# A change to a kernel

A Trainium2 kernel in raw Bass. Each change is traced through the code before it is run; then its result is given, and at the end why.

## The inputs

The reference program's inputs, by name, type and shape:

~~~text
L0_attn_normalized_resid_pre: float32 [16, 512, 128]
L0_attn_Qs: float32 [16, 128, 64]
L0_attn_Qbs: float32 [16, 64]
L0_attn_Ks: float32 [16, 128, 64]
L0_attn_Kbs: float32 [16, 64]
L0_attn_Vs: float32 [16, 128, 64]
L0_attn_Vbs: float32 [16, 64]
L0_attn_O: float32 [16, 64, 128]
L0_attn_Ob: float32 [128]
L0_ffn_w_gate: float32 [352, 128]
L0_ffn_w_up: float32 [352, 128]
L0_ffn_w_down: float32 [128, 352]
~~~

## The kernel

This version passes the check below. Parts that the changes do not touch are left out, as marked.

~~~python
import concourse.bass as bass
from concourse import mybir
from contextlib import ExitStack
def preln_block_kernel(nc, x, wq, bq, wk, bk, wv, bv, wo, bo, w_gate, w_up, w_down, out):
    f32, f32r, i32 = mybir.dt.float32, mybir.dt.float32r, mybir.dt.int32
    bf16 = mybir.dt.bfloat16
    ALU, ACT, AX = mybir.AluOpType, mybir.ActivationFunctionType, mybir.AxisListType
    NB, SEQ, D = x.shape
    NH, _, DH = wq.shape
    NI = w_gate.shape[0]
    P = 128
    NT = SEQ // P
    NPAIR = NH // 2
    HEADS, PAIRS, GROUPS, TILES = NB * NH, NB * NPAIR, NB * NH // 4, NB * NT
    ICH = [(a, min(P, NI - a)) for a in range(0, NI, P)]
    BLK = 16
    XBLK, HBLK = D // BLK, NI // BLK
    EPS, MASKED = 1e-5, -1e30
    ROUND = 1.5 * 2 ** 22
    SHRINK = 1 - 2.0 ** -22
    EXPONENT = 0x7F800000
    S_CHUNKS = [[(3, 0, 512)], [(2, 0, 384), (0, 384, 128)], [(1, 0, 256)]]
    T_CHUNKS = [[(0, 0, 512)], [(1, 0, 384), (3, 384, 128)], [(2, 0, 256)]]
    CHUNK_AT, CHUNK_LEN = [0, 512, 1024], [512, 512, 256]
    P_AT = {j: CHUNK_AT[c] + o for c, ch in enumerate(T_CHUNKS) for j, o, _ in ch}
    PLEN = sum(CHUNK_LEN)
    FIN, OPROJ, ZT, PV, SCORE, MAXT, MAXS, PROJ = 22, 23, 24, 25, 26, 30, 31, 33
    VPROJ, XT, XNORM, XSTAT, LOAD = 34, 35, 36, 37, 39
    FSTAT, FSCALE, FQUANT, FUP, FH1, FH2, FTR, FDOWN = 7, 6, 5, 4, 3, 2, 1, 0
    PERIOD = 2 * NH
    TURNS = NB // 2 - 1
    xv = x.rearrange("b (j p) d -> b p j d", p=P)
    ov = out.rearrange("b (j p) d -> (b j) p d", p=P)
    ctx = ExitStack()
    with ctx:
        def sb(name, shape, dt=f32):
            return ctx.enter_context(nc.sbuf_tensor(name, shape, dt))
        def sem(name):
            return ctx.enter_context(nc.semaphore(name))
        wq_in = sb("wq_in", [P, NH, DH])
        wk_in = sb("wk_in", [P, NH, DH])
        wv_in = sb("wv_in", [P, NH, DH])
        bq_row = sb("bq_row", [1, NH * DH])
        bk_row = sb("bk_row", [1, NH * DH])
        bv_row = sb("bv_row", [1, NH * DH])
        wo_sb = sb("wo_sb", [P, NPAIR, D])
        bo_col = sb("bo_col", [P, 1])
        wg_in = sb("wg_in", [P, len(ICH), D])
        wu_in = sb("wu_in", [P, len(ICH), D])
        wd_in = sb("wd_in", [P, NI])
        ident = sb("ident", [P, P])
        diff = sb("diff", [P, P])
        unit0 = sb("unit0", [1, P])
        mask = sb("mask", [P, SEQ], bf16)
        half_pow = sb("half_pow", [P, NT])
        qa = sb("qa", [P, P])
        ka = sb("ka", [P, P])
        a_hi = sb("a_hi", [P, NH, P], f32r)
        a_lo = sb("a_lo", [P, NH, P], f32r)
        va_hi = sb("va_hi", [P, NH * DH], f32r)
        va_lo = sb("va_lo", [P, NH * DH], f32r)
        wgT = sb("wgT", [P, NI])
        wuT = sb("wuT", [P, NI])
        wdT = sb("wdT", [P, len(ICH), D])
        x_in = sb("x_in", [P, 2, NT, D])
        xstat = sb("xstat", [P, NT, 6])
        xmv = sb("xmv", [P, NT, 2])
        xvar = sb("xvar", [P, NT])
        xrstd = sb("xrstd", [P, NT])
# ... lines 70 to 73 left out
        q_lo = sb("q_lo", [P, 8, SEQ], f32r)
        v1 = sb("v1", [P, 2, NT, NH, DH + 1])
        rowmax = sb("rowmax", [P, 2, 4 * NT])
        negmax = sb("negmax", [4 * NT, 2, P], f32r)
# ... lines 78 to 90 left out
        xqT = sb("xqT", [P, P])
        th = sb("th", [P, NI])
        ha = sb("ha", [P, NI])
        hh = sb("hh", [P, NI])
        hq = sb("hq", [P, NI])
        hqT = sb("hqT", [P, len(ICH), P])
        y_out = sb("y_out", [P, 2, D])
        q_max = sb("q_max", [P, HBLK])
        q_scale = sb("q_scale", [P, HBLK])
        q_rec = sb("q_rec", [P, HBLK])
        q_y = sb("q_y", [P, NI])
        q_e = sb("q_e", [P, NI])
        bank = [ctx.enter_context(nc.psum_tensor(f"bank{i}", [P, 512], f32)) for i in range(8)]
        s_bank, t_bank = bank[0:2], bank[2:4]
        aux, zb, acc = bank[4:6], bank[6], bank[7]
        passed = sem("passed")
        ld_w, ld_f = sem("ld_w"), sem("ld_f")
        consts_set, diff_set = sem("consts_set"), sem("diff_set")
        dve_set = sem("dve_set")
        prep_pe, prep_act, prep_dve = sem("prep_pe"), sem("prep_act"), sem("prep_dve")
        wquant = sem("wquant")
        x_loaded, x_stats, x_rstd, x_normed = sem("x_loaded"), sem("x_stats"), sem("x_rstd"), sem("x_normed")
        xt_done, xhi_done, xlo_done = sem("xt_done"), sem("xhi_done"), sem("xlo_done")
        v_done, v_taken = sem("v_done"), sem("v_taken")
        proj_done, qhi_done, qlo_done = sem("proj_done"), sem("qhi_done"), sem("qlo_done")
        s_done = [sem(f"s_done{c}") for c in range(3)]
        s_maxed = [sem(f"s_maxed{c}") for c in range(3)]
        maxt_done, neg_done, neg_placed = sem("maxt_done"), sem("neg_done"), sem("neg_placed")
        t_done = [sem(f"t_done{c}") for c in range(3)]
        exp_done = [sem(f"exp_done{c}") for c in range(3)]
        masked, pv_done, z_normed = sem("masked"), sem("pv_done"), sem("z_normed")
        zt_done, zt_taken, o_done, attn_taken = sem("zt_done"), sem("zt_taken"), sem("o_done"), sem("attn_taken")
        fin_done, x1_done = sem("fin_done"), sem("x1_done")
        f_stats, f_rstd, f_quant = sem("f_stats"), sem("f_rstd"), sem("f_quant")
        xqt_done, xqt_taken = sem("xqt_done"), sem("xqt_taken")
        gate_done, tanh_done, gate_taken = sem("gate_done"), sem("tanh_done"), sem("gate_taken")
        up_done, h_done, hquant = sem("up_done"), sem("h_done"), sem("hquant")
        ht_done, ht_taken, down_done, y_done = sem("ht_done"), sem("ht_taken"), sem("down_done"), sem("y_done")
        stored = [sem("stored0"), sem("stored1")]
        class Slot:
            def __init__(self, t, turn=None):
                self.t, self.turn = t, turn
            def due(self, lead, limit, every=1, phase=0):
                n = self.t + lead - phase
                if n % every:
                    return None
                k = n // every
                if self.turn is None and not 0 <= k < limit:
                    return None
                return k
            def n(self, k, every=1, each=1):
                if self.turn is None:
                    return each * k
                return self.turn * (each * PERIOD // every) + each * k
        def wait(eng, s, sm, k, every=1, each=1):
            if s.turn is None:
                if k > 0:
                    eng.wait_ge(sm, each * k)
            else:
                assert k > 0
                eng.wait_ge(sm, s.n(k, every, each))
        def wait_alone(eng, s, sm, k, every=1, each=1):
            wait(eng, s, sm, k, every, each)
            eng.sem_inc(passed, 1)
        def walk(eng, do):
            for t in range(-LOAD, 0):
                do(Slot(t))
            with eng.Fori(0, TURNS) as turn:
                for t in range(PERIOD):
                    do(Slot(t, turn))
            for t in range(TURNS * PERIOD, HEADS):
                do(Slot(t))
        def aux_users(s):
            users = []
            def add(kind, k, sm, every=1):
                if k is not None:
                    users.append((kind, k, sm, every))
            add("fin", s.due(FIN, NB, NH, NH - 1), x1_done, NH)
            add("xqT", s.due(FUP, TILES, 4), xqt_taken, 4)
            add("hqT", s.due(FTR, TILES, 4), ht_taken, 4)
            add("down", s.due(FDOWN, TILES, 4), y_done, 4)
            add("maxT", s.due(MAXT, GROUPS, 4, 3), neg_done, 4)
            add("xT", s.due(XT, NB, NH), xlo_done, NH)
            vc = s.due(VPROJ, NB * NH)
            if vc is not None and vc % NH < 2 * NT:
                add("v", vc // NH * 2 * NT + vc % NH, v_taken, 2)
            add("proj", s.due(PROJ, HEADS), qlo_done, 1)
            add("gate", s.due(FUP, TILES, 4), gate_taken, 4)
            add("up", s.due(FUP, TILES, 4), h_done, 4)
            add("zT", s.due(ZT, PAIRS, 2, 1), zt_taken, 2)
            return users
        aux_at, in_turn = {}, 0
# ... lines 183 to 189 left out
        assert in_turn % 2 == 0
        def aux_of(s, kind):
            return aux[aux_at[s.t, kind] % 2]
        def wait_aux_free(s, kind):
            at = aux_at[s.t, kind]
            if at < 2:
                return
            t, (_, k, sm, every) = users_seen[at - 2]
            if s.turn is None and 0 <= t < PERIOD:
                k += (TURNS - 1) * PERIOD // every
            wait(nc.tensor, s, sm, k + 1, every)
        block = ctx.enter_context(nc.Block())
        @block.sync
        def _(sp):
            sp.sem_inc(stored[0], 16)
            sp.sem_inc(stored[1], 16)
            for dst, src in ((wq_in, wq), (wk_in, wk), (wv_in, wv)):
                sp.dma_start(dst[:, :, :], src.rearrange("h d k -> d h k")).then_inc(ld_w, 16)
            for dst, src in ((bq_row, bq), (bk_row, bk), (bv_row, bv)):
                sp.dma_start(dst[:, :], src.rearrange("(o h) k -> o (h k)", o=1)).then_inc(ld_w, 16)
            sp.dma_start(wo_sb[:, :, :], wo.rearrange("(p a) k d -> (a k) p d", a=2)).then_inc(ld_w, 16)
            sp.dma_start(bo_col[:, :], bo.rearrange("(d o) -> d o", o=1)).then_inc(ld_w, 16)
            for dst, src in ((wg_in, w_gate), (wu_in, w_up)):
                for c, (a, m) in enumerate(ICH):
                    sp.dma_start(dst[0:m, c, :], src[a:a + m, :]).then_inc(ld_f, 16)
            sp.dma_start(wd_in[:, :], w_down).then_inc(ld_f, 16)
            def do(s):
                b = s.due(LOAD, NB, NH)
                if b is not None:
                    src = xv[b] if s.turn is None else xv[s.n(b, NH) & (NB - 1)]
                    wait_alone(sp, s, x1_done, b - 1, NH)
                    sp.dma_start(x_in[:, b % 2, :, :], src).then_inc(x_loaded, 16)
                g = s.due(MAXT, GROUPS, 4, 3)
                if g is not None:
                    wait_alone(sp, s, neg_done, g + 1, 4)
                    wait(sp, s, qlo_done, 4 * g + 4, 1)
                    at = 4 * (g % 2)
                    sp.dma_start(q_lo[0:1, at:at + 4, :].bitcast(f32),
                                 negmax[:, g % 2, :].bitcast(f32)).then_inc(neg_placed, 16)
                f = s.due(FDOWN, TILES, 4)
                if f is not None:
                    dst = ov[f] if s.turn is None else ov[s.n(f, 4)]
                    wait_alone(sp, s, y_done, f + 1, 4)
                    sp.dma_start(dst, y_out[:, f % 2, :]).then_inc(stored[f % 2], 16)
            walk(sp, do)
            sp.wait_ge(stored[0], 16 * (TILES // 2 + 1))
            sp.wait_ge(stored[1], 16 * (TILES // 2 + 1))
        @block.gpsimd
        def _(pool):
            nc.gpsimd.memset(ident[:, :], 1.0)
            nc.gpsimd.memset(half_pow[:, :], -0.5)
            nc.gpsimd.memset(unit0[:, :], 0.0)
            nc.gpsimd.memset(mask[:, :], 0.0)
            pool.drain()
            nc.gpsimd.memset(unit0[0:1, 0:1], 1.0)
            nc.gpsimd.affine_select(ident[:, :], ident[:, :], pattern=[[-1, P]], compare_op=ALU.is_equal,
                                    fill=0.0, base=0, channel_multiplier=1)
            nc.gpsimd.affine_select(mask[:, SEQ - P:SEQ], mask[:, SEQ - P:SEQ], pattern=[[-1, P]],
                                    compare_op=ALU.is_ge, fill=MASKED, base=0, channel_multiplier=1)
            pool.drain()
            nc.gpsimd.tensor_copy(diff[:, :], ident[:, :])
            pool.drain()
            nc.gpsimd.memset(diff[0:1, :], -1.0)
            pool.drain()
            nc.gpsimd.memset(diff[:, 0:1], 0.0)
            pool.drain()
            pool.sem_inc(consts_set, 1)
            def do(s):
                h = s.due(SCORE, HEADS)
                b = s.due(XSTAT, NB, NH)
                f = s.due(FSTAT, TILES, 4)
                if b is not None:
                    wait_alone(pool, s, x_stats, b + 1, NH)
                    nc.gpsimd.tensor_scalar(xvar[:, :], xmv[:, :, 1], EPS, None, ALU.add)
                    pool.drain()
                    nc.gpsimd.tensor_tensor(xrstd[:, :], xvar[:, :], half_pow[:, :], ALU.pow).then_inc(x_rstd, 1)
                if f is not None:
                    wait_alone(pool, s, f_stats, f + 1, 4)
                    nc.gpsimd.tensor_scalar(fvar[:, :], fmv[:, 1:2], EPS, None, ALU.add)
                    pool.drain()
                    nc.gpsimd.tensor_tensor(frstd[:, :], fvar[:, :], half_pow[:, 0:1], ALU.pow).then_inc(f_rstd, 1)
                if h is not None:
                    for c, chunk in enumerate(T_CHUNKS):
                        wait_alone(pool, s, exp_done[c], h + 1)
                        for j, _, _ in chunk:
                            blk = probs[:, h % 2, P_AT[j]:P_AT[j] + P]
                            last = nc.gpsimd.affine_select(blk, blk, pattern=[[1, P]], compare_op=ALU.is_ge,
                                                           fill=0.0, base=0, channel_multiplier=-1)
                    last.then_inc(masked, 1)
            walk(pool, do)
        @block.scalar
        def _(act):
            for p in range(NPAIR):
                act.wait_ge(prep_pe, 2 * p + 1)
                nc.scalar.activation(qa[:, :], s_bank[0][:, 0:P], ACT.Copy, scale=DH ** -0.5).then_inc(prep_act, 1)
                act.wait_ge(prep_pe, 2 * p + 2)
                nc.scalar.activation(a_hi[:, 2 * p, :], t_bank[0][:, 0:P], ACT.Copy)
                nc.scalar.activation(a_hi[:, 2 * p + 1, :], t_bank[1][:, 0:P], ACT.Copy).then_inc(prep_act, 1)
            for n in range(2):
                act.wait_ge(prep_pe, 2 * NPAIR + n + 1)
                nc.scalar.activation(va_hi[:, 512 * n:512 * n + 512], s_bank[n][:, :],
                                     ACT.Copy).then_inc(prep_act, 1)
            act.wait_ge(prep_pe, 2 * NPAIR + 3)
            nc.scalar.activation(wgT[:, :], t_bank[0][:, 0:NI], ACT.Copy)
            nc.scalar.activation(wuT[:, :], t_bank[1][:, 0:NI], ACT.Copy)
            for c, (a, m) in enumerate(ICH):
                last = nc.scalar.activation(wdT[0:m, c, :], acc[0:m, P * c:P * c + P], ACT.Copy)
            last.then_inc(prep_act, 1)
            def do(s):
                fd, ft = s.due(FUP, TILES, 4), s.due(FTR, TILES, 4)
                h = s.due(SCORE, HEADS)
                def exp(c):
                    if h is None:
                        return
                    wait(act, s, t_done[c], h + 1)
                    if c == 0:
                        wait(act, s, pv_done, h - 1)
                    at, m = CHUNK_AT[c], CHUNK_LEN[c]
                    nc.scalar.activation(probs[:, h % 2, at:at + m], t_bank[(3 * h + c) % 2][:, 0:m],
                                         ACT.Exp).then_inc(exp_done[c], 1)
                b = s.due(OPROJ, NB, NH, NH - 1)
                if fd is not None:
                    wait(act, s, xqt_done, fd + 1, 4)
                    wait(act, s, up_done, fd, 4)
                    nc.scalar.activation(xqT[:, :], aux_of(s, "xqT")[:, 0:P], ACT.Copy).then_inc(xqt_taken, 1)
                if ft is not None:
                    wait(act, s, ht_done, ft + 1, 4)
                    wait(act, s, down_done, ft, 4)
                    nc.scalar.activation(hqT[:, 0:2, :], aux_of(s, "hqT")[:, 0:2 * P], ACT.Copy)
                    m = ICH[2][1]
                    nc.scalar.activation(hqT[0:m, 2, :], aux_of(s, "hqT")[0:m, 2 * P:3 * P], ACT.Copy).then_inc(ht_taken, 1)
                exp(0)
                g = s.due(MAXT, GROUPS, 4, 3)
                if g is not None:
                    wait(act, s, maxt_done, g + 1, 4)
                    wait(act, s, neg_placed, g - 1, 4, 16)
                    nc.scalar.activation(negmax[:, g % 2, :], aux_of(s, "maxT")[0:4 * NT, 0:P], ACT.Copy,
                                         scale=-1.0).then_inc(neg_done, 1)
                xb = s.due(XT, NB, NH)
                if xb is not None:
                    wait(act, s, xt_done, xb + 1, NH)
                    wait(act, s, t_done[2], NH * (xb - 1))
                    nc.scalar.activation(x_hi[:, xb % 2, :], aux_of(s, "xT")[:, :], ACT.Copy).then_inc(xhi_done, 1)
                vc = s.due(VPROJ, NB * NH)
                if vc is not None and vc % NH < 2 * NT:
                    vb, c = vc // NH, vc % NH
                    wait(act, s, v_done, 2 * NT * vb + c + 1, 2)
                    if c == 0:
                        wait(act, s, pv_done, NH * (vb - 1))
                    j, n = c // 2, c % 2
                    nc.scalar.activation(v1[:, vb % 2, j, NH // 2 * n:NH // 2 * (n + 1), 0:DH],
                                         aux_of(s, "v")[:, :].rearrange("p (h k) -> p h k", k=DH),
                                         ACT.Copy).then_inc(v_taken, 1)
                hp = s.due(PROJ, HEADS)
                if hp is not None:
                    wait(act, s, proj_done, hp + 1)
                    wait(act, s, t_done[2], hp - 7)
                    nc.scalar.activation(q_hi[:, hp % 8, :], aux_of(s, "proj")[:, :], ACT.Copy).then_inc(qhi_done, 1)
                exp(1)
                if fd is not None:
                    wait(act, s, gate_done, fd + 1, 4)
                    wait(act, s, gate_taken, fd, 4)
                    nc.scalar.activation(th[:, :], aux_of(s, "gate")[:, 0:NI], ACT.Tanh, scale=0.5).then_inc(tanh_done, 1)
                exp(2)
                p = s.due(ZT, PAIRS, 2, 1)
                if p is not None:
                    wait(act, s, zt_done, p + 1, 2)
                    wait(act, s, o_done, p - 1, 2)
                    nc.scalar.activation(zT[:, p % 2, :], aux_of(s, "zT")[:, :], ACT.Copy).then_inc(zt_taken, 1)
                if b is not None:
                    wait(act, s, o_done, NPAIR * (b + 1), 2)
                    wait(act, s, fin_done, b, NH)
                    nc.scalar.activation(attnT[:, :], acc[:, :], ACT.Identity,
                                         bias=bo_col[:, 0:1]).then_inc(attn_taken, 1)
            walk(act, do)
        @block.vector
        def _(dve):
            def blocks(ap):
                return ap.rearrange("p (n k) -> p n k", k=BLK)
            def over_block(ap, m, nb):
                return ap.rearrange("p (n o) -> p n o", o=1).to_broadcast([m, nb, BLK])
            def fp4_scale(src, m, nb):
                nc.vector.tensor_reduce(q_max[0:m, 0:nb], blocks(src), AX.X, ALU.max, apply_absolute_value=True)
                dve.drain()
                nc.vector.tensor_scalar(q_scale[0:m, 0:nb], q_max[0:m, 0:nb], 1.0 / 6.0, 1e-12, ALU.mult, ALU.max)
                dve.drain()
                nc.vector.reciprocal(q_rec[0:m, 0:nb], q_scale[0:m, 0:nb])
                dve.drain()
            def fp4_units(src, m, nb):
                n = nb * BLK
                y, e = q_y[0:m, 0:n], q_e[0:m, 0:n]
                nc.vector.scalar_tensor_tensor(blocks(y), blocks(src), SHRINK,
                                               over_block(q_rec[0:m, 0:nb], m, nb), ALU.mult, ALU.mult)
                dve.drain()
                nc.vector.tensor_scalar(e.bitcast(i32), y.bitcast(i32), EXPONENT, None, ALU.bitwise_and)
                dve.drain()
                nc.vector.tensor_scalar(e, e, 1.0, None, ALU.max)
                dve.drain()
            def fp4_round(dst, m, nb):
                n = nb * BLK
                y, e = q_y[0:m, 0:n], q_e[0:m, 0:n]
                nc.vector.scalar_tensor_tensor(y, e, ROUND, y, ALU.mult, ALU.add)
                dve.drain()
                nc.vector.scalar_tensor_tensor(y, e, -ROUND, y, ALU.mult, ALU.add)
                dve.drain()
                return nc.vector.tensor_tensor(blocks(dst), blocks(y), over_block(q_scale[0:m, 0:nb], m, nb),
                                               ALU.mult)
            nc.vector.memset(xn[:, :, 0:1], 1.0)
            nc.vector.memset(v1[:, 0, :, :, DH:DH + 1], 1.0)
            nc.vector.memset(v1[:, 1, :, :, DH:DH + 1], 1.0).then_inc(dve_set, 1)
            dve.wait_ge(ld_f, 16 * (2 * len(ICH) + 1))
            for w in (wg_in, wu_in):
                for c, (a, m) in enumerate(ICH):
                    fp4_scale(w[0:m, c, :], m, XBLK)
                    fp4_units(w[0:m, c, :], m, XBLK)
                    fp4_round(w[0:m, c, :], m, XBLK)
                    dve.drain()
            fp4_scale(wd_in[:, :], P, HBLK)
            fp4_units(wd_in[:, :], P, HBLK)
            fp4_round(wd_in[:, :], P, HBLK).then_inc(wquant, 1)
            for p in range(NPAIR):
                dve.wait_ge(prep_pe, 2 * p + 1)
                dve.wait_ge(prep_act, 2 * p + 1)
                nc.vector.tensor_copy(ka[:, :], s_bank[0][:, P:2 * P]).then_inc(prep_dve, 1)
                dve.wait_ge(prep_act, 2 * p + 2)
                for a in range(2):
                    last = nc.vector.tensor_tensor(a_lo[:, 2 * p + a, :], t_bank[a][:, 0:P],
                                                   a_hi[:, 2 * p + a, :].bitcast(f32), ALU.subtract)
                last.then_inc(prep_dve, 1)
            for n in range(2):
                dve.wait_ge(prep_act, 2 * NPAIR + n + 1)
                nc.vector.tensor_tensor(va_lo[:, 512 * n:512 * n + 512], s_bank[n][:, :],
                                        va_hi[:, 512 * n:512 * n + 512].bitcast(f32),
                                        ALU.subtract).then_inc(prep_dve, 1)
            def do(s):
                h = s.due(MAXS, HEADS)
                def row_max(c):
                    if h is None:
                        return
                    g = h // 4
                    if c == 0 and h % 4 == 0:
                        wait(dve, s, maxt_done, g - 1, 4)
                    wait_alone(dve, s, s_done[c], h + 1)
                    for i, at, m in S_CHUNKS[c]:
                        col = NT * (h % 4) + i
                        last = nc.vector.tensor_tensor_reduce(
                            out=junk[:, h % 2, i, 0:m], in0=s_bank[(3 * h + c) % 2][:, at:at + m],
                            in1=mask[:, SEQ - m:SEQ], scale=1.0, scalar=-3e38, op0=ALU.add, op1=ALU.max,
                            accum_out=rowmax[:, g % 2, col:col + 1])
                    last.then_inc(s_maxed[c], 1)
# ... lines 440 to 453 left out
                if b is not None:
                    wait(dve, s, fin_done, b + 1, NH)
                    nc.vector.tensor_tensor(x1[:, b % 2, :, :], aux_of(s, "fin")[:, :].rearrange("p (j d) -> p j d", d=D),
                                            x_in[:, b % 2, :, :], ALU.add).then_inc(x1_done, 1)
                f = s.due(FDOWN, TILES, 4)
                if f is not None:
                    wait(dve, s, down_done, f + 1, 4)
                    wait(dve, s, stored[f % 2], f // 2 + 1, 8, 16)
                    nc.vector.tensor_tensor(y_out[:, f % 2, :], aux_of(s, "down")[:, 0:D], x1[:, f // NT % 2, f % NT, :],
                                            ALU.add).then_inc(y_done, 1)
                row_max(1)
                fq, f1, f2 = s.due(FQUANT, TILES, 4), s.due(FH1, TILES, 4), s.due(FH2, TILES, 4)
# ... lines 466 to 470 left out
                if f2 is not None:
                    wait(dve, s, ht_done, f2, 4)
                    fp4_round(hq[:, :], P, HBLK).then_inc(hquant, 1)
                hp = s.due(PROJ, HEADS)
                if hp is not None:
                    wait(dve, s, qhi_done, hp + 1)
                    nc.vector.tensor_tensor(q_lo[:, hp % 8, :], aux_of(s, "proj")[:, :], q_hi[:, hp % 8, :].bitcast(f32),
                                            ALU.subtract).then_inc(qlo_done, 1)
                b = s.due(XT, NB, NH)
                if b is not None:
                    wait(dve, s, xhi_done, b + 1, NH)
                    nc.vector.tensor_tensor(x_lo[:, b % 2, :], aux_of(s, "xT")[:, :], x_hi[:, b % 2, :].bitcast(f32),
                                            ALU.subtract).then_inc(xlo_done, 1)
                row_max(2)
                f = s.due(FUP, TILES, 4)
# ... lines 486 to 511 left out
                if fs is not None:
                    wait(dve, s, f_rstd, fs + 1, 4)
                    nc.vector.tensor_scalar(fn[:, :], x1[:, fs // NT % 2, fs % NT, :], fmv[:, 0:1], frstd[:, 0:1],
                                            ALU.subtract, ALU.mult)
                    dve.drain()
                    fp4_scale(fn[:, :], P, XBLK)
                if fq is not None:
                    wait(dve, s, xqt_done, fq, 4)
                    fp4_round(xq[:, :], P, XBLK).then_inc(f_quant, 1)
                if f1 is not None:
                    fp4_units(hh[:, :], P, HBLK)
                f = s.due(FSTAT, TILES, 4)
                if f is not None:
                    if f % NT == 0:
                        wait(dve, s, x1_done, f // NT + 1, NH)
                    nc.vector.bn_stats(fstat[:, :], x1[:, f // NT % 2, f % NT, :])
                    dve.drain()
                    nc.vector.bn_aggr(fmv[:, :], fstat[:, :]).then_inc(f_stats, 1)
            walk(dve, do)
        @block.tensor
        def _(pe):
            def split3(dst, st, mv, first=True):
                nc.tensor.matmul(dst, st[0], mv[0], start=True, stop=False)
                nc.tensor.matmul(dst, st[0], mv[1], start=False, stop=False)
                return nc.tensor.matmul(dst, st[1], mv[0], start=False, stop=True)
            pe.wait_ge(ld_w, 16 * 8)
            pe.wait_ge(consts_set, 1)
            for p in range(NPAIR):
                if p:
                    pe.wait_ge(prep_dve, 2 * p - 1)
                for w, row, at in ((wq_in, bq_row, 0), (wk_in, bk_row, P)):
                    nc.tensor.matmul(s_bank[0][:, at:at + P], w[:, 2 * p:2 * p + 2, :], diff[:, :],
                                     start=True, stop=False)
                    last = nc.tensor.matmul(s_bank[0][:, at:at + P], row[0:1, P * p:P * p + P], unit0[0:1, :],
                                            start=False, stop=True)
                last.then_inc(prep_pe, 1)
                pe.wait_ge(prep_dve, 2 * p + 1)
                for a in range(2):
                    last = nc.tensor.matmul(t_bank[a][:, 0:P], qa[DH * a:DH * a + DH, :],
                                            ka[DH * a:DH * a + DH, :], start=True, stop=True)
                last.then_inc(prep_pe, 1)
            for n in range(2):
                nc.tensor.matmul(s_bank[n][:, :], diff[:, :], wv_in[:, NH // 2 * n:NH // 2 * (n + 1), :],
                                 start=True, stop=False)
                nc.tensor.matmul(s_bank[n][:, :], unit0[0:1, :], bv_row[0:1, 512 * n:512 * n + 512],
                                 start=False, stop=True).then_inc(prep_pe, 1)
            pe.wait_ge(prep_dve, 2 * NPAIR)
            pe.wait_ge(wquant, 1)
            for w, dst in ((wg_in, t_bank[0]), (wu_in, t_bank[1])):
                for c, (a, m) in enumerate(ICH):
                    nc.tensor.transpose(dst[:, a:a + m], w[0:m, c, :], ident[0:m, 0:m])
            for c, (a, m) in enumerate(ICH):
                last = nc.tensor.transpose(acc[0:m, P * c:P * c + P], wd_in[:, a:a + m], ident[:, :])
            last.then_inc(prep_pe, 1)
            pe.wait_ge(prep_act, 2 * NPAIR + 3)
            pe.wait_ge(prep_dve, 2 * NPAIR + 2)
            pe.wait_ge(dve_set, 1)
            def do(s):
                hs, ht, hp, hv = (s.due(n, HEADS) for n in (MAXS, SCORE, PROJ, PV))
                def max_scores(c):
                    if hs is None:
                        return
                    b = hs // NH % 2
                    if c == 0:
                        wait(pe, s, qhi_done, hs + 1)
                        wait(pe, s, s_maxed[1], hs)
                    if c == 1:
                        wait(pe, s, s_maxed[2], hs)
                    if c == 2:
                        wait(pe, s, s_maxed[0], hs + 1)
                    for i, at, m in S_CHUNKS[c]:
                        last = nc.tensor.matmul(s_bank[(3 * hs + c) % 2][:, at:at + m],
                                                q_hi[:, hs % 8, P * i:P * i + P], x_hi[:, b, 0:m],
                                                start=True, stop=True)
                    last.then_inc(s_done[c], 1)
# ... lines 587 to 604 left out
                def values(tiles):
# ... lines 606 to 610 left out
                        wait(pe, s, z_normed, hv)
                        if hv % NH == 0:
                            wait(pe, s, v_taken, 2 * NT * (hv // NH + 1), 2)
                    for i in tiles:
                        for j in range(i + 1):
                            at = P_AT[j] + P * (i - j)
                            last = nc.tensor.matmul(zb[:, (DH + 1) * i:(DH + 1) * (i + 1)],
                                                    probs[:, hv % 2, at:at + P], v1[:, b, j, hv % NH, :],
                                                    start=(j == 0), stop=(j == i))
                    if tiles[-1] == NT - 1:
                        last.then_inc(pv_done, 1)
                fd, ft, fy = s.due(FUP, TILES, 4), s.due(FTR, TILES, 4), s.due(FDOWN, TILES, 4)
                max_scores(0)
                b = s.due(FIN, NB, NH, NH - 1)
                if b is not None:
                    wait(pe, s, attn_taken, b + 1, NH)
                    wait_aux_free(s, "fin")
                    for j in range(NT):
                        last = nc.tensor.transpose(aux_of(s, "fin")[:, P * j:P * j + P], attnT[:, P * j:P * j + P], ident[:, :])
                    last.then_inc(fin_done, 1)
                scores(0)
                if fd is not None:
                    wait(pe, s, f_quant, fd + 1, 4)
                    wait_aux_free(s, "xqT")
                    nc.tensor.transpose(aux_of(s, "xqT")[:, 0:P], xq[:, :], ident[:, :]).then_inc(xqt_done, 1)
                if ft is not None:
                    wait(pe, s, hquant, ft + 1, 4)
                    wait_aux_free(s, "hqT")
                    for c, (a, m) in enumerate(ICH):
                        last = nc.tensor.transpose(aux_of(s, "hqT")[0:m, P * c:P * c + P], hq[:, a:a + m], ident[:, :])
                    last.then_inc(ht_done, 1)
                if fy is not None:
# ... lines 643 to 650 left out
                if g is not None:
                    wait(pe, s, s_maxed[1], 4 * g + 4)
                    wait(pe, s, s_maxed[2], 4 * g + 4)
                    wait_aux_free(s, "maxT")
                    nc.tensor.transpose(aux_of(s, "maxT")[0:4 * NT, 0:P], rowmax[:, g % 2, :], ident[:, :]).then_inc(maxt_done, 1)
                b = s.due(XT, NB, NH)
                if b is not None:
# ... lines 658 to 680 left out
                if fd is not None:
                    wait(pe, s, xqt_taken, fd + 1, 4)
                    wait_aux_free(s, "gate")
                    nc.tensor.matmul(aux_of(s, "gate")[:, 0:NI], xqT[:, :], wgT[:, :], start=True, stop=True).then_inc(gate_done, 1)
                values([0, 1, 2])
                if fd is not None:
                    wait_aux_free(s, "up")
                    nc.tensor.matmul(aux_of(s, "up")[:, 0:NI], xqT[:, :], wuT[:, :], start=True, stop=True).then_inc(up_done, 1)
                scores(2)
                values([3])
# ... lines 691 to 698 left out
                if p is not None:
                    wait(pe, s, zt_taken, p + 1, 2)
                    if p % NPAIR == 0:
                        wait(pe, s, attn_taken, p // NPAIR, NH)
                    nc.tensor.matmul(acc[:, :], wo_sb[:, p % NPAIR, :], zT[:, p % 2, :], start=(p % NPAIR == 0),
                                     stop=(p % NPAIR == NPAIR - 1)).then_inc(o_done, 1)
            walk(pe, do)
_INS = ['L0_attn_normalized_resid_pre', 'L0_attn_Qs', 'L0_attn_Qbs', 'L0_attn_Ks', 'L0_attn_Kbs', 'L0_attn_Vs',
        'L0_attn_Vbs', 'L0_attn_O', 'L0_attn_Ob', 'L0_ffn_w_gate', 'L0_ffn_w_up', 'L0_ffn_w_down']
def kernel(**inputs):
# ... lines 709 to 714 left out
    for name in _INS:
        a = _np.ascontiguousarray(inputs[name])
        arrays[f"in_{name}"] = a
        args.append(nc.dram_tensor(f"in_{name}", a.shape, _mybir.dt.from_np(a.dtype), kind="ExternalInput").ap())
    shape = inputs[_INS[0]].shape
    args.append(nc.dram_tensor("out_x", shape, _mybir.dt.float32, kind="ExternalOutput").ap())
# ... lines 721 to 723 left out
~~~

## The check

Each version is built for the chip and then run in the instruction-level simulator with its race detector on. The run must end, and the outputs must be finite and agree with the reference within bounds. A version can fail by a data race, a semaphore race, a deadlock, NaN or inf, wrong values, a read of memory that it has not written, or a refusal by the build. The simulator fills memory that was never written with NaN and refuses most reads of bytes that still belong to an earlier tile. The race detector takes semaphore waits and drains, with what follows from them, as order. Queue order serves between TensorE's matmuls and transposes, except in the row-tile case below; on another engine it does not order a compute instruction's write after an earlier compute instruction's read, whatever the distance. It also counts as data races, when nothing orders them, two engines on one PSUM bank and 32-partition quadrant, reads included; two matmuls from different row tiles of one tiling mode into one bank and quadrant; and two Pool instructions in which different Q7 cores both read or both write the same 16 partitions, the cores being counted from each operand's start partition. A wait on an engine's compute instruction covers its earlier compute instructions. Most reads of SBUF or PSUM bytes last written under another tensor's name are refused, padding included.

## Change 1, to the kernel above

~~~diff
--- before.py
+++ after.py
@@ -27,6 +27,7 @@
     FIN, OPROJ, ZT, PV, SCORE, MAXT, MAXS, PROJ = 22, 23, 24, 25, 26, 30, 31, 33
     VPROJ, XT, XNORM, XSTAT, LOAD = 34, 35, 36, 37, 39
     FSTAT, FSCALE, FQUANT, FUP, FH1, FH2, FTR, FDOWN = 7, 6, 5, 4, 3, 2, 1, 0
+    WQUANT, WT = -16, -8
     PERIOD = 2 * NH
     TURNS = NB // 2 - 1
     xv = x.rearrange("b (j p) d -> b p j d", p=P)
@@ -53,8 +54,8 @@
         unit0 = sb("unit0", [1, P])
         mask = sb("mask", [P, SEQ], bf16)
         half_pow = sb("half_pow", [P, NT])
-        qa = sb("qa", [P, P])
-        ka = sb("ka", [P, P])
+        qa = sb("qa", [P, 2, P])
+        ka = sb("ka", [P, 2, P])
         a_hi = sb("a_hi", [P, NH, P], f32r)
         a_lo = sb("a_lo", [P, NH, P], f32r)
         va_hi = sb("va_hi", [P, NH * DH], f32r)
@@ -103,12 +104,15 @@
         bank = [ctx.enter_context(nc.psum_tensor(f"bank{i}", [P, 512], f32)) for i in range(8)]
         s_bank, t_bank = bank[0:2], bank[2:4]
         aux, zb, acc = bank[4:6], bank[6], bank[7]
+        am_bank = [t_bank, aux]
         passed = sem("passed")
         ld_w, ld_f = sem("ld_w"), sem("ld_f")
         consts_set, diff_set = sem("consts_set"), sem("diff_set")
         dve_set = sem("dve_set")
-        prep_pe, prep_act, prep_dve = sem("prep_pe"), sem("prep_act"), sem("prep_dve")
-        wquant = sem("wquant")
+        qk_done, qa_set, ka_set = sem("qk_done"), sem("qa_set"), sem("ka_set")
+        am_done, ahi_set, alo_set = sem("am_done"), sem("ahi_set"), sem("alo_set")
+        vw_done, vahi_set, valo_set = sem("vw_done"), sem("vahi_set"), sem("valo_set")
+        wquant, wt_done, wt_taken = sem("wquant"), sem("wt_done"), sem("wt_taken")
         x_loaded, x_stats, x_rstd, x_normed = sem("x_loaded"), sem("x_stats"), sem("x_rstd"), sem("x_normed")
         xt_done, xhi_done, xlo_done = sem("xt_done"), sem("xhi_done"), sem("xlo_done")
         v_done, v_taken = sem("v_done"), sem("v_taken")
@@ -165,6 +169,9 @@
             def add(kind, k, sm, every=1):
                 if k is not None:
                     users.append((kind, k, sm, every))
+            if s.t == WT:
+                for n, kind in enumerate(("wg", "wu", "wd")):
+                    add(kind, n, wt_taken)
             add("fin", s.due(FIN, NB, NH, NH - 1), x1_done, NH)
             add("xqT", s.due(FUP, TILES, 4), xqt_taken, 4)
             add("hqT", s.due(FTR, TILES, 4), ht_taken, 4)
@@ -279,22 +286,23 @@
             walk(pool, do)
         @block.scalar
         def _(act):
-            for p in range(NPAIR):
-                act.wait_ge(prep_pe, 2 * p + 1)
-                nc.scalar.activation(qa[:, :], s_bank[0][:, 0:P], ACT.Copy, scale=DH ** -0.5).then_inc(prep_act, 1)
-                act.wait_ge(prep_pe, 2 * p + 2)
-                nc.scalar.activation(a_hi[:, 2 * p, :], t_bank[0][:, 0:P], ACT.Copy)
-                nc.scalar.activation(a_hi[:, 2 * p + 1, :], t_bank[1][:, 0:P], ACT.Copy).then_inc(prep_act, 1)
+            for p in range(NPAIR + 1):
+                if p < NPAIR:
+                    act.wait_ge(qk_done, p + 1)
+                    if p >= 2:
+                        act.wait_ge(am_done, p - 1)
+                    nc.scalar.activation(qa[:, p % 2, :], s_bank[p % 2][:, 0:P], ACT.Copy,
+                                         scale=DH ** -0.5).then_inc(qa_set, 1)
+                if p >= 1:
+                    act.wait_ge(am_done, p)
+                    for a in range(2):
+                        last = nc.scalar.activation(a_hi[:, 2 * p - 2 + a, :], am_bank[(p - 1) % 2][a][:, 0:P],
+                                                    ACT.Copy)
+                    last.then_inc(ahi_set, 1)
             for n in range(2):
-                act.wait_ge(prep_pe, 2 * NPAIR + n + 1)
+                act.wait_ge(vw_done, n + 1)
                 nc.scalar.activation(va_hi[:, 512 * n:512 * n + 512], s_bank[n][:, :],
-                                     ACT.Copy).then_inc(prep_act, 1)
-            act.wait_ge(prep_pe, 2 * NPAIR + 3)
-            nc.scalar.activation(wgT[:, :], t_bank[0][:, 0:NI], ACT.Copy)
-            nc.scalar.activation(wuT[:, :], t_bank[1][:, 0:NI], ACT.Copy)
-            for c, (a, m) in enumerate(ICH):
-                last = nc.scalar.activation(wdT[0:m, c, :], acc[0:m, P * c:P * c + P], ACT.Copy)
-            last.then_inc(prep_act, 1)
+                                     ACT.Copy).then_inc(vahi_set, 1)
             def do(s):
                 fd, ft = s.due(FUP, TILES, 4), s.due(FTR, TILES, 4)
                 h = s.due(SCORE, HEADS)
@@ -307,6 +315,14 @@
                     at, m = CHUNK_AT[c], CHUNK_LEN[c]
                     nc.scalar.activation(probs[:, h % 2, at:at + m], t_bank[(3 * h + c) % 2][:, 0:m],
                                          ACT.Exp).then_inc(exp_done[c], 1)
+                if s.t == WT:
+                    for n, (kind, dst) in enumerate((("wg", wgT), ("wu", wuT))):
+                        act.wait_ge(wt_done, n + 1)
+                        nc.scalar.activation(dst[:, :], aux_of(s, kind)[:, 0:NI], ACT.Copy).then_inc(wt_taken, 1)
+                    act.wait_ge(wt_done, 3)
+                    for c, (a, m) in enumerate(ICH):
+                        last = nc.scalar.activation(wdT[0:m, c, :], aux_of(s, "wd")[0:m, P * c:P * c + P], ACT.Copy)
+                    last.then_inc(wt_taken, 1)
                 b = s.due(OPROJ, NB, NH, NH - 1)
                 if fd is not None:
                     wait(act, s, xqt_done, fd + 1, 4)
@@ -397,31 +413,33 @@
             nc.vector.memset(xn[:, :, 0:1], 1.0)
             nc.vector.memset(v1[:, 0, :, :, DH:DH + 1], 1.0)
             nc.vector.memset(v1[:, 1, :, :, DH:DH + 1], 1.0).then_inc(dve_set, 1)
-            dve.wait_ge(ld_f, 16 * (2 * len(ICH) + 1))
-            for w in (wg_in, wu_in):
-                for c, (a, m) in enumerate(ICH):
-                    fp4_scale(w[0:m, c, :], m, XBLK)
-                    fp4_units(w[0:m, c, :], m, XBLK)
-                    fp4_round(w[0:m, c, :], m, XBLK)
-                    dve.drain()
-            fp4_scale(wd_in[:, :], P, HBLK)
-            fp4_units(wd_in[:, :], P, HBLK)
-            fp4_round(wd_in[:, :], P, HBLK).then_inc(wquant, 1)
-            for p in range(NPAIR):
-                dve.wait_ge(prep_pe, 2 * p + 1)
-                dve.wait_ge(prep_act, 2 * p + 1)
-                nc.vector.tensor_copy(ka[:, :], s_bank[0][:, P:2 * P]).then_inc(prep_dve, 1)
-                dve.wait_ge(prep_act, 2 * p + 2)
-                for a in range(2):
-                    last = nc.vector.tensor_tensor(a_lo[:, 2 * p + a, :], t_bank[a][:, 0:P],
-                                                   a_hi[:, 2 * p + a, :].bitcast(f32), ALU.subtract)
-                last.then_inc(prep_dve, 1)
+            for p in range(NPAIR + 1):
+                if p < NPAIR:
+                    dve.wait_ge(qa_set, p + 1)
+                    if p >= 2:
+                        dve.wait_ge(am_done, p - 1)
+                    nc.vector.tensor_copy(ka[:, p % 2, :], s_bank[p % 2][:, P:2 * P]).then_inc(ka_set, 1)
+                if p >= 1:
+                    dve.wait_ge(ahi_set, p)
+                    for a in range(2):
+                        last = nc.vector.tensor_tensor(a_lo[:, 2 * p - 2 + a, :], am_bank[(p - 1) % 2][a][:, 0:P],
+                                                       a_hi[:, 2 * p - 2 + a, :].bitcast(f32), ALU.subtract)
+                    last.then_inc(alo_set, 1)
             for n in range(2):
-                dve.wait_ge(prep_act, 2 * NPAIR + n + 1)
+                dve.wait_ge(vahi_set, n + 1)
                 nc.vector.tensor_tensor(va_lo[:, 512 * n:512 * n + 512], s_bank[n][:, :],
                                         va_hi[:, 512 * n:512 * n + 512].bitcast(f32),
-                                        ALU.subtract).then_inc(prep_dve, 1)
+                                        ALU.subtract).then_inc(valo_set, 1)
+            pieces = [(m, w[0:m, c, :], XBLK) for w in (wg_in, wu_in) for c, (a, m) in enumerate(ICH)]
+            pieces.append((P, wd_in[:, :], HBLK))
             def do(s):
+                if s.turn is None and 0 <= s.t - WQUANT < len(pieces):
+                    m, w, nb = pieces[s.t - WQUANT]
+                    dve.wait_ge(ld_f, 16 * len(pieces))
+                    dve.drain()
+                    fp4_scale(w, m, nb)
+                    fp4_units(w, m, nb)
+                    fp4_round(w, m, nb).then_inc(wquant, 1)
                 h = s.due(MAXS, HEADS)
                 def row_max(c):
                     if h is None:
@@ -530,41 +548,40 @@
             walk(dve, do)
         @block.tensor
         def _(pe):
-            def split3(dst, st, mv, first=True):
+            def split3(dst, st, mv):
                 nc.tensor.matmul(dst, st[0], mv[0], start=True, stop=False)
                 nc.tensor.matmul(dst, st[0], mv[1], start=False, stop=False)
                 return nc.tensor.matmul(dst, st[1], mv[0], start=False, stop=True)
             pe.wait_ge(ld_w, 16 * 8)
             pe.wait_ge(consts_set, 1)
-            for p in range(NPAIR):
-                if p:
-                    pe.wait_ge(prep_dve, 2 * p - 1)
-                for w, row, at in ((wq_in, bq_row, 0), (wk_in, bk_row, P)):
-                    nc.tensor.matmul(s_bank[0][:, at:at + P], w[:, 2 * p:2 * p + 2, :], diff[:, :],
-                                     start=True, stop=False)
-                    last = nc.tensor.matmul(s_bank[0][:, at:at + P], row[0:1, P * p:P * p + P], unit0[0:1, :],
-                                            start=False, stop=True)
-                last.then_inc(prep_pe, 1)
-                pe.wait_ge(prep_dve, 2 * p + 1)
-                for a in range(2):
-                    last = nc.tensor.matmul(t_bank[a][:, 0:P], qa[DH * a:DH * a + DH, :],
-                                            ka[DH * a:DH * a + DH, :], start=True, stop=True)
-                last.then_inc(prep_pe, 1)
+            for p in range(NPAIR + 1):
+                if p < NPAIR:
+                    if p >= 2:
+                        pe.wait_ge(qa_set, p - 1)
+                        pe.wait_ge(ka_set, p - 1)
+                    for w, row, at in ((wq_in, bq_row, 0), (wk_in, bk_row, P)):
+                        nc.tensor.matmul(s_bank[p % 2][:, at:at + P], w[:, 2 * p:2 * p + 2, :], diff[:, :],
+                                         start=True, stop=False)
+                        last = nc.tensor.matmul(s_bank[p % 2][:, at:at + P], row[0:1, P * p:P * p + P],
+                                                unit0[0:1, :], start=False, stop=True)
+                    last.then_inc(qk_done, 1)
+                if p >= 1:
+                    pe.wait_ge(qa_set, p)
+                    pe.wait_ge(ka_set, p)
+                    if p >= 3:
+                        pe.wait_ge(alo_set, p - 2)
+                    for a in range(2):
+                        last = nc.tensor.matmul(am_bank[(p - 1) % 2][a][:, 0:P],
+                                                qa[DH * a:DH * a + DH, (p - 1) % 2, :],
+                                                ka[DH * a:DH * a + DH, (p - 1) % 2, :], start=True, stop=True)
+                    last.then_inc(am_done, 1)
             for n in range(2):
                 nc.tensor.matmul(s_bank[n][:, :], diff[:, :], wv_in[:, NH // 2 * n:NH // 2 * (n + 1), :],
                                  start=True, stop=False)
                 nc.tensor.matmul(s_bank[n][:, :], unit0[0:1, :], bv_row[0:1, 512 * n:512 * n + 512],
-                                 start=False, stop=True).then_inc(prep_pe, 1)
-            pe.wait_ge(prep_dve, 2 * NPAIR)
-            pe.wait_ge(wquant, 1)
-            for w, dst in ((wg_in, t_bank[0]), (wu_in, t_bank[1])):
-                for c, (a, m) in enumerate(ICH):
-                    nc.tensor.transpose(dst[:, a:a + m], w[0:m, c, :], ident[0:m, 0:m])
-            for c, (a, m) in enumerate(ICH):
-                last = nc.tensor.transpose(acc[0:m, P * c:P * c + P], wd_in[:, a:a + m], ident[:, :])
-            last.then_inc(prep_pe, 1)
-            pe.wait_ge(prep_act, 2 * NPAIR + 3)
-            pe.wait_ge(prep_dve, 2 * NPAIR + 2)
+                                 start=False, stop=True).then_inc(vw_done, 1)
+            pe.wait_ge(alo_set, NPAIR)
+            pe.wait_ge(valo_set, 2)
             pe.wait_ge(dve_set, 1)
             def do(s):
                 hs, ht, hp, hv = (s.due(n, HEADS) for n in (MAXS, SCORE, PROJ, PV))
@@ -620,6 +637,18 @@
                     if tiles[-1] == NT - 1:
                         last.then_inc(pv_done, 1)
                 fd, ft, fy = s.due(FUP, TILES, 4), s.due(FTR, TILES, 4), s.due(FDOWN, TILES, 4)
+                if s.t == WT:
+                    pe.wait_ge(wquant, 2 * len(ICH) + 1)
+                    for kind, w in (("wg", wg_in), ("wu", wu_in)):
+                        wait_aux_free(s, kind)
+                        for c, (a, m) in enumerate(ICH):
+                            last = nc.tensor.transpose(aux_of(s, kind)[:, a:a + m], w[0:m, c, :], ident[0:m, 0:m])
+                        last.then_inc(wt_done, 1)
+                    wait_aux_free(s, "wd")
+                    for c, (a, m) in enumerate(ICH):
+                        last = nc.tensor.transpose(aux_of(s, "wd")[0:m, P * c:P * c + P], wd_in[:, a:a + m],
+                                                   ident[:, :])
+                    last.then_inc(wt_done, 1)
                 max_scores(0)
                 b = s.due(FIN, NB, NH, NH - 1)
                 if b is not None:
~~~

### Trace

1. The diff, hunk by hunk.
- Adds slots `WQUANT, WT = -16, -8`.
- `qa`, `ka` become `[P, 2, P]`.
- `am_bank = [t_bank, aux]`; `prep_*` give way to nine semaphores, plus `wt_done`, `wt_taken`.
- `aux_users` gains `wg`, `wu`, `wd` at slot -8, freed by `wt_taken`.
- ScalarE prep loop runs `NPAIR + 1` trips, on `s_bank[p % 2]` and `am_bank[(p - 1) % 2]`; weight copies leave.
- ScalarE `do`: `wgT`, `wuT`, `wdT` copied from `aux` at slot -8.
- VectorE prep loop skewed alike; weight quantisation moves into slots from -16.
- TensorE prep loop skewed; transposes and the `wquant`, `prep_act` waits leave.
- TensorE `do`: weight transposes into `aux` at slot -8.

2. Sizes. `va_hi` is filled in two 512-column halves, so `NH * DH` = 1024; a pair fills 128 rows, so DH = 64, NH = 16, NPAIR = 8, PERIOD = 32, NT = 4. The `hqT` code uses three chunks, so `pieces` has 7 entries: 16·7 = 112 matches the seven `ld_f` DMAs, and `2 * len(ICH) + 1` = 7 matches the `wquant` increments.

3. Is `s_bank[p % 2]` overwritten while still read? Pair p is written by TensorE (`qk_done` → p+1), read by ScalarE after `act.wait_ge(qk_done, p + 1)`, then by VectorE after `dve.wait_ge(qa_set, p + 1)`, so the two readers never overlap on the bank. Trip 2 rewrites bank 0 after `qa_set ≥ 1`, `ka_set ≥ 1`, the readers of pair 0. Trip 5 rewrites bank 1 after counts of 4, pair 3. Trip 7 after counts of 6, pair 5. Closed by `pe.wait_ge(ka_set, p - 1)`.

4. Are the `qa`/`ka` slots rewritten under a matmul? The product of pair n is issued in trip n+1 and raises `am_done` to n+1; the Trainium skill (TensorE: Matmul & The Clock Gate) states that matmuls complete in program order, so the increment on `last` stands for both. Pair 2 rewrites slot 0 after `am_done ≥ 1` (pair 0), pair 7 rewrites slot 1 after `am_done ≥ 6` (pair 5), on both engines. Reads follow `qa_set ≥ p`, `ka_set ≥ p`, the counts of pair p-1. The wait values fit.

5. `am_bank`. Pairs 0, 2, 4, 6 use banks 2, 3; pairs 1, 3, 5, 7 use banks 4, 5. Row tile a = 0 and row tile a = 1 go to different banks, and each bank sees one row tile only in this loop. ScalarE reads after `am_done ≥ p`, VectorE after `ahi_set ≥ p`. Trip 3 (pair 2) waits `alo_set ≥ 1`, pair 0's last reader; trip 8 (pair 7) waits `alo_set ≥ 6`, pair 5's. VectorE's wait on `ahi_set` carries ScalarE's reads along. No conflict.

6. Does the skew block? TensorE: qk0, qk1, am0 (needs qa0, ka0), qk2, am1 (qa1, ka1), qk3, am2 (qa2, ka2, alo0). ScalarE: qa0, qa1, ahi0, qa2 (qk2, am0), ahi1. VectorE: ka0, ka1, alo0, ka2, alo1. Each need is met by an item earlier in the other lists. Trip 8 holds only the second half on all three engines, and all six counters end at 8.

7. The `vw` matmuls carry no wait of their own. They write `s_bank[0]`, `s_bank[1]`, last read for pairs 6 and 7; trip 8 has just passed `qa_set ≥ 8` and `ka_set ≥ 8`, which cover both. `vahi_set` keeps VectorE behind ScalarE per bank. `pe.wait_ge(alo_set, NPAIR)` and `pe.wait_ge(valo_set, 2)` free banks 0 to 5 and publish `a_hi`, `a_lo`, `va_hi`, `va_lo`. That also protects the first two `aux` users, for which `wait_aux_free` returns at `at < 2`.

8. Quantisation in slots -16 to -10. It shares `q_max`, `q_scale`, `q_rec`, `q_y`, `q_e` with the FFN path. Each piece opens with `dve.drain()`, which orders its writes after the previous `fp4_round`. The FFN path starts at slot -7 (`FSTAT` = 7), whose drain between `bn_stats` and `bn_aggr` comes before any FFN scratch write; `fp4_scale(fn…)` at -6 has a drain in front as well. `ld_f ≥ 112` is the full count of DMAs that SyncE issues before its walk. In-place writes follow their reads across drains.

9. The `aux` rotation. Slot -10 has proj 23; slot -9 has proj 24, zT 7 (v: 25 % 16 = 9, not below 8; maxT: 18 % 4 ≠ 0); slot -8 has wg, wu, wd, proj 25 (`xqT` gives k = -1, dropped). Two places back: wg waits `qlo_done ≥ 25`, wu `zt_taken ≥ 8`, wd `wt_taken ≥ 1`, proj 25 `wt_taken ≥ 2`, fin 0 (slot -7) `wt_taken ≥ 3`. ScalarE raises `wt_taken` to 1, 2, 3 in that order. TensorE issues the three first in the slot, as the list has them. Three extra users flip the bank parity of all later users alike; the loop has t ≥ 0, so `in_turn` keeps its count. The lines that fill `aux_at` and the proj and zT matmuls are left out.

10. Can slot -8 deadlock? TensorE needs `wquant ≥ 7` (VectorE, slot -10), `zt_taken ≥ 8` (ScalarE, slot -9), `qlo_done ≥ 25` (VectorE, slot -9), all resting on TensorE slots up to -9 in the printed lines. ScalarE opens slot -8 with `wt_done ≥ 1`, raised before TensorE's wait on `wt_taken ≥ 1`. ScalarE's `exp(0)` comes after, and TensorE's `scores(0)` too. No cycle; the bodies of `scores` and part of `values` are left out.

11. Waits lost with the removed block. `prep_act ≥ 2 * NPAIR + 3` ordered `wgT`, `wuT`, `wdT` before their matmuls. The first gate matmul (fd = 0, slot -4) follows `wait(pe, s, xqt_taken, fd + 1, 4)`, an increment on a ScalarE instruction issued after the slot -8 copies, so it covers them; up and down (slot 0) come later on TensorE. VectorE's order after `consts_set` for `mask` survives through `qa_set`, `qk_done`. `acc` loses a user and needs no wait at p = 0.

12. Operands. The transposes write fp32 `aux[:, a:a + m]` and `aux[0:m, 128c:128c + 128]`, at most 384 of 512 columns; ScalarE reads exactly those ranges under the same bank names. `qa[64a:64a + 64, slot, :]` starts at partition 0 or 64, as does `ka`. Semaphores rise from 63 to 71, against the 256 on the core in the Trainium skill (Trainium Kernel Development and Optimization), of which some are reserved. SBUF grows by 1 KiB per partition; the total cannot be formed.

13. Weighing. No fault was found in the printed lines. The riskiest new access is the `wd` transpose into the bank that ScalarE has just read for `wgT`, closed by `wait_aux_free(s, "wd")`, which resolves to `wt_taken ≥ 1`; next is the first read of `wgT`, closed by the `xqt_taken` wait. The remaining doubt lies in the unprinted `aux_at` lines. The version is expected to pass.

Verdict before the run: it passes the check (chance of passing: 88 in 100).

### Result

The version passed the check.

## Why change 1 passed

A near version failed with a data race:

~~~text
PsumBankConflict: PSUM bank conflict (core 0): PE WRITE(bank2) and the earlier PE WRITE(bank2) both use PSUM bank 2, partitions 0-31, and nothing orders them: the earlier instruction is PE instruction #9 and engine PE is only synchronized with PE instructions through #4. PSUM collision: two Tensor Engine matmuls from different row tiles (stationary operands at SBUF partitions 0 and 64, tiling mode 64x128) write the same PSUM bank quadrant (partitions 0-127 and 0-127) without ordering. The PE array runs different row tiles of one tiling mode concurrently; on trn2 this is NRT error 1004 (PSUM_COLLISION) at 4 or more fp32 columns per matmul and silently wrong sums at 1-2 columns.
[cut]
~~~

From that version to this one:

~~~diff
--- before.py
+++ after.py
@@ -105,4 +105,5 @@
         s_bank, t_bank = bank[0:2], bank[2:4]
         aux, zb, acc = bank[4:6], bank[6], bank[7]
+        am_bank = [t_bank, aux]
         passed = sem("passed")
         ld_w, ld_f = sem("ld_w"), sem("ld_f")
@@ -295,7 +296,8 @@
                 if p >= 1:
                     act.wait_ge(am_done, p)
-                    nc.scalar.activation(a_hi[:, 2 * p - 2:2 * p, :],
-                                         t_bank[(p - 1) % 2][:, 0:2 * P].rearrange("p (h f) -> p h f", f=P),
-                                         ACT.Copy).then_inc(ahi_set, 1)
+                    for a in range(2):
+                        last = nc.scalar.activation(a_hi[:, 2 * p - 2 + a, :], am_bank[(p - 1) % 2][a][:, 0:P],
+                                                    ACT.Copy)
+                    last.then_inc(ahi_set, 1)
             for n in range(2):
                 act.wait_ge(vw_done, n + 1)
@@ -420,8 +422,8 @@
                 if p >= 1:
                     dve.wait_ge(ahi_set, p)
-                    nc.vector.tensor_tensor(a_lo[:, 2 * p - 2:2 * p, :],
-                                            t_bank[(p - 1) % 2][:, 0:2 * P].rearrange("p (h f) -> p h f", f=P),
-                                            a_hi[:, 2 * p - 2:2 * p, :].bitcast(f32),
-                                            ALU.subtract).then_inc(alo_set, 1)
+                    for a in range(2):
+                        last = nc.vector.tensor_tensor(a_lo[:, 2 * p - 2 + a, :], am_bank[(p - 1) % 2][a][:, 0:P],
+                                                       a_hi[:, 2 * p - 2 + a, :].bitcast(f32), ALU.subtract)
+                    last.then_inc(alo_set, 1)
             for n in range(2):
                 dve.wait_ge(vahi_set, n + 1)
@@ -570,5 +572,5 @@
                         pe.wait_ge(alo_set, p - 2)
                     for a in range(2):
-                        last = nc.tensor.matmul(t_bank[(p - 1) % 2][:, P * a:P * a + P],
+                        last = nc.tensor.matmul(am_bank[(p - 1) % 2][a][:, 0:P],
                                                 qa[DH * a:DH * a + DH, (p - 1) % 2, :],
                                                 ka[DH * a:DH * a + DH, (p - 1) % 2, :], start=True, stop=True)
~~~

The tightest place is the pair of products `qa[DH * a:DH * a + DH, (p - 1) % 2, :]` against `ka`, issued back to back with no wait between them. With DH = 64, the stationary operand starts at partition 0 for a = 0 and at 64 for a = 1: two row tiles, each writing all 128 output partitions.

The rule comes from the message, and the Trainium skill (PSUM — Partial Sum Buffer) agrees: matmuls from different row tiles of one tiling mode may not write one bank and quadrant without ordering, even at disjoint columns.

The near version double-buffered by pair and put both row tiles into `t_bank[(p - 1) % 2][:, P * a:P * a + P]`. For pair 0 that is `bank2` twice, matching the message: partitions 0 and 64, mode 64x128. Pairs 0 and 1 issue eight matmuls first, so the earlier instruction #9 is likely the a = 0 product of pair 0.

The kernel before the change was safe through `t_bank[a]`. This version keeps the split with `am_bank = [t_bank, aux]` and `am_bank[(p - 1) % 2][a][:, 0:P]`: banks 2 and 4 take a = 0 only, banks 3 and 5 take a = 1 only. Reuse two pairs later sits behind `pe.wait_ge(alo_set, p - 2)`. A chip run of either version: not run.

The trace in hindsight. One clause of step 8 is false as worded: `ld_f ≥ 112` counts the seven `ld_f` DMAs only, while SyncE also issues eight `ld_w` DMAs before its walk. The wait is still the full count of `ld_f`, so the step's conclusion stands. Step 5 decided it: the two row tiles of a pair go to different banks, the very property the near version lacked. Step 13 ranked the `wd` transpose and the first `wgT` read as riskiest and left the row-tile split unnamed. Steps 9 and 10 rested on left-out lines: the filling of `aux_at`, the proj and zT matmuls, `scores` and part of `values`. The pass settles, for the simulator, that the three extra `aux` users at slot -8 rotate without conflict or deadlock, and that the build has room for the eight added semaphores and for the added 1 KiB per partition, whose total step 12 left open.

To carry over. When PSUM outputs are re-banked for double buffering, check the start partition of each matmul's stationary operand: back-to-back matmuls from different row tiles (here 0 and 64) of one tiling mode may not write one bank and quadrant without a wait or an explicit drain between them; separate banks avoid the conflict, and disjoint columns of one bank do not suffice.
